# A change to a kernel

A Trainium2 kernel in Tile for eight cores. Each change is traced through the code before it is run; then its result is given, and at the end why.

## The inputs

From the reference program:

~~~python
kernel_name = 'mk_xattn_ffn_d1_seqx_r2_0ca223'
~~~

The reference program's inputs, by name, type and shape, before any split over the cores:

~~~text
x: bfloat16 [4, 1024, 1024]
ctx_1024: bfloat16 [4, 1024, 512]
L0_xattn_in_proj_w: bfloat16 [1024, 512]
L0_xattn_conv_w: bfloat16 [1024, 4]
L0_xattn_conv_b: bfloat16 [1024]
L0_xattn_x_proj_w: bfloat16 [64, 1024]
L0_xattn_dt_proj_w: bfloat16 [1024, 32]
L0_xattn_dt_proj_b: bfloat16 [1024]
L0_xattn_A_log: bfloat16 [1024, 16]
L0_xattn_D: bfloat16 [1024]
L0_ffn_W_base: bfloat16 [1024, 1024]
L0_ffn_b_base: bfloat16 [1024]
L0_ffn_W_router: bfloat16 [8, 1024]
L0_ffn_A_w: bfloat16 [8, 8, 1024]
L0_ffn_B_w: bfloat16 [8, 1024, 8]
~~~

## The kernel

This version passes the check below. Lines that stand in the diff are not repeated here, as marked.

~~~python
from contextlib import ExitStack
from concourse import mybir, bass
from concourse.libnrt import PhysicalAddress, get_dma_mask_from_physical, logical_to_physical_core_id
AF = mybir.ActivationFunctionType
ALU = mybir.AluOpType
# ... lines 6 to 13 stand in the diff
    b = ("core_a", "core_b")
    return {
        "x": (b, None, None),
        "ctx_1024": (b, None, None),
        "L0_xattn_in_proj_w": ("hbm", None),
        "L0_xattn_conv_w": ("hbm", None),
        "L0_xattn_conv_b": ("hbm",),
        "L0_xattn_x_proj_w": (None, "hbm"),
        "L0_xattn_dt_proj_w": ("hbm", None),
        "L0_xattn_dt_proj_b": ("hbm",),
        "L0_xattn_A_log": ("hbm", None),
        "L0_xattn_D": ("hbm",),
    }
def kernel(tc, ins, outs):
    with ExitStack() as ctx:
        _body(ctx, tc, ins, outs)
def _body(ctx, tc, ins, outs):
    nc = tc.nc
    out = outs[0]
    x = ins["x"]
    NCH = len(CHUNKS)
    TM = max(CHUNKS)
    pid = nc.sync.partition_id()
    pid2 = nc.partition_id(engines={ET.SP, ET.Pool})
    hs = nc.sync.snap(pid % 2)
    hn = nc.sync.snap(1 - hs)
    cst = ctx.enter_context(tc.sbuf_pool(name="cst", bufs=1))
    pa = ctx.enter_context(tc.sbuf_pool(name="pa", bufs=4))
    ph = ctx.enter_context(tc.sbuf_pool(name="ph", bufs=6))
    pc = ctx.enter_context(tc.sbuf_pool(name="pc", bufs=1))
    pw = ctx.enter_context(tc.sbuf_pool(name="pw", bufs=1))
    p2 = ctx.enter_context(tc.sbuf_pool(name="p2", bufs=2))
    psd = ctx.enter_context(tc.psum_pool(name="psd", bufs=2))
    psy = ctx.enter_context(tc.psum_pool(name="psy", bufs=2))
    psm = ctx.enter_context(tc.psum_pool(name="psm", bufs=2))
    def mm(out, lhsT, rhs, start, stop):
        nc.tensor.matmul(out, lhsT=lhsT, rhs=rhs, start=start, stop=stop, skip_group_check=True)
    ident = cst.tile([P, P], bf, name="ident")
    nc.gpsimd.memset(ident[:], 1.0)
    nc.gpsimd.affine_select(out=ident[:], in_=ident[:], pattern=[[1, P]], compare_op=ALU.is_equal,
                            fill=0.0, base=0, channel_multiplier=-1)
    ones = cst.tile([P, P], bf, name="ones")
    nc.vector.memset(ones[:], 1.0 / 1024.0)
    mhalf = cst.tile([P, 1], f32, name="mhalf")
    nc.vector.memset(mhalf[:], -0.5)
    ipn = ph.tile([P, 4, 512], bf, name="ipn", tag="h")
    nc.sync.dma_start(out=ipn[:], in_=ins["L0_xattn_in_proj_w"][:, :].rearrange("(j p) d -> p j d", p=P))
    ctxn = [ph.tile([P, 4, 512], bf, name=f"ctxn{g}", tag="h") for g in range(2)]
    for g in range(4):
        nc.sync.dma_start(out=ctxn[g // 2][:, (g % 2) * 2:(g % 2) * 2 + 2, :],
                          in_=ins["ctx_1024"][0, g * 256:(g + 1) * 256, :].rearrange("(j p) d -> p j d", p=P))
    cw16 = cst.tile([P, 4, 4], bf, name="cw16")
# ... lines 66 to 72 stand in the diff
    db16 = cst.tile([P, 4], bf, name="db16")
    nc.scalar.dma_start(out=db16[:], in_=ins["L0_xattn_dt_proj_b"][:].rearrange("(j p) -> p j", p=P))
    al16 = cst.tile([P, 4, 16], bf, name="al16")
# ... lines 76 to 98 stand in the diff
    for c in range(NCH):
        nb = CHUNKS[c] // 256
        for k in range(nb):
            blkof[(c, k)] = blk
            blk += 1
    def xnat_load(c, k):
        r0 = STARTS[c] + k * 128
        rows = bass.ds(hs * (CHUNKS[c] // 2) + r0, 128)
# ... lines 107 to 120 stand in the diff
    nc.vector.tensor_scalar(out=Af[:], in0=Aexp[:], scalar1=-1.0, scalar2=None, op0=ALU.mult)
    def evac(eng, out, in_):
        if eng == "A":
# ... lines 124 to 171 stand in the diff
    def z_silu(js):
        for j in js:
            nc.scalar.activation(out=sz[:, j, :], in_=sz[:, j, :], func=AF.Silu, scale=zrs[:, j:j + 1], bias=znb[:, j:j + 1])
# ... lines 175 to 294 stand in the diff
        for et in range(4):
            for n0 in range(0, 16, nn):
                PIECES.append((c, et, n0, nn))
    NP = len(PIECES)
    AT, HT, HP, PY = {}, {}, {}, {}
    def p_clear(i):
        if i >= NP:
            return
        c, et, n0, nn = PIECES[i]
        AT[i] = pa.tile([P, nn, CHUNKS[c]], f32, name="a", tag="a")
        nc.gpsimd.memset(AT[i][:, :, 0:1], 0.0)
    def p_exp(i):
        if i >= NP:
            return
# ... lines 309 to 315 stand in the diff
        c, et, n0, nn = PIECES[i]
        if c > 0 and n0 == 0:
            HP[(c, et)] = hp = p2.tile([P, 16], bf, name="hp", tag="hp")
# ... lines 319 to 325 stand in the diff
            HT[i] = ph.tile([P, nn, T], bf, name="h", tag="h")
        db = psd.tile([P, hn_, T], f32, name="db", tag="db")
# ... lines 328 to 335 stand in the diff
            out=HT[i][:, hf * hn_:(hf + 1) * hn_, :].rearrange("p n t -> p (n t)"),
            data0=AT[i][:, hf * hn_:(hf + 1) * hn_, :].rearrange("p n t -> p (n t)"),
            data1=db[:].rearrange("p n t -> p (n t)"), initial=0.0, op0=ALU.mult, op1=ALU.add)
    def p_mul(i):
        c, et, n0, nn = PIECES[i]
        T = CHUNKS[c]
        h = HT[i]
        if c < NCH - 1:
            nc.gpsimd.tensor_copy(out=S[c]["hl"][:, et, n0:n0 + nn].unsqueeze(2), in_=h[:, :, T - 1:T])
        eng = nc.vector if i in DVE_MUL else nc.gpsimd
        eng.tensor_tensor(out=h[:], in0=h[:], in1=S[c]["Cb"][:, n0:n0 + nn, :], op=ALU.mult)
    def p_sum(i):
        if not 0 <= i < NP:
            return
        c, et, n0, nn = PIECES[i]
# ... lines 351 to 357 stand in the diff
    def p_gate(i):
        if not 0 <= i < NP:
            return
        c, et, n0, nn = PIECES[i]
        T, c0 = CHUNKS[c], STARTS[c]
# ... lines 363 to 374 stand in the diff
    WS = {}
    def w_load(jp):
        half = jp // 2
        base = hs if half == 0 else hn
        r = bass.ds(base * 512 + (jp % 2) * 256, 256)
        WS[jp] = wn = ph.tile([P, 2, 1024], bf, name="wn", tag="h")
        for q, hv in ((0, hs), (1, hn)):
# ... lines 382 to 387 stand in the diff
            for k in range(4):
                for j in range(2):
                    nc.tensor.transpose(pt[:, k, j * P:(j + 1) * P], wn[:, j, (k2 * 4 + k) * P:(k2 * 4 + k + 1) * P], ident[:])
            evac("A", WT[:, k2 * 4:k2 * 4 + 4, jp * 256:(jp + 1) * 256], pt[:])
    def wr_load():
        WS["ran"] = ran = ph.tile([72, 1024], bf, name="ran", tag="h")
        for q, hv in ((0, hs), (1, hn)):
            nc.sync.dma_start(out=ran[0:8, q * 512:(q + 1) * 512], in_=ins["L0_ffn_W_router"][:, bass.ds(hv * 512, 512)])
            nc.sync.dma_start(out=ran[8:72, q * 512:(q + 1) * 512],
                              in_=ins["L0_ffn_A_w"][:, :, bass.ds(hv * 512, 512)].rearrange("e r d -> (e r) d"))
        WS["bwn"] = bwn = ph.tile([P, 8, 8, 8], bf, name="bwn", tag="h")
        for e in range(8):
            for q, hv in ((0, hs), (1, hn)):
                nc.sync.dma_start(out=bwn[:, q * 4:(q + 1) * 4, e, :],
                                  in_=ins["L0_ffn_B_w"][e, bass.ds(hv * 512, 512), :].rearrange("(j p) r -> p j r", p=P))
# ... lines 403 to 408 stand in the diff
            nc.tensor.transpose(pt[:, k, :], ran[:, k * P:(k + 1) * P], ident[0:72, 0:72])
        evac("A", WT[:, :, 1024:1096], pt[:])
        pt = psm.tile([64, 8, P], bf, name="ptb", tag="m")
        for ob in range(8):
# ... lines 413 to 418 stand in the diff
            for k in range(8):
                mm(pcs[:], ones[:], WT[:, k, g * 512:(g + 1) * 512], k == 0, k == 7)
            nc.scalar.activation(out=cs[:, g * 512:(g + 1) * 512], in_=pcs[0:1, :], func=AF.Copy, scale=1024.0)
        nc.sync.dma_start(out=Bw[65:66, :], in_=cs[:])
        pcs = psm.tile([P, 72], f32, name="pcs2", tag="m")
        for k in range(8):
# ... lines 425 to 436 stand in the diff
            for i in range(4):
# ... lines 438 to 445 stand in the diff
        for i in range(8):
            mm(pr[:, 0:73], x2[:, i, :], WT[:, i, 1024:1097], i == 0, False)
        for i in range(8):
            mm(pr[:, 73:74], sq[:, i, :], ones[:, 0:1], False, i == 7)
        ra = p2.tile([P, 74], f32, name="ra", tag="ra")
        nc.vector.tensor_copy(out=ra[:], in_=pr[:])
        nm = ra[:, 72:73]
        va = p2.tile([P, 2], f32, name="va", tag="va")
# ... lines 454 to 477 stand in the diff
        gs = p2.tile([P, 1], f32, name="gs", tag="gs")
# ... lines 479 to 494 stand in the diff
        for g in range(2):
            po = psm.tile([P, 512], f32, name="po2", tag="m")
# ... lines 497 to 562 stand in the diff
                p_exp(i + 2)
                p_carry(i + 1)
                p_scan(i, 0)
            p_sum(i - LAG)
            if i < NP:
                p_scan(i, 1)
                p_mul(i)
# ... lines 570 to 580 stand in the diff
~~~

## The check

Each version is built for the chip and then run in the instruction-level simulator with its race detector on. The run must end, and the outputs must be finite and agree with the reference within bounds. A version can fail by a data race, a semaphore race, a deadlock, NaN or inf, wrong values, a read of memory that it has not written, or a refusal by the build. The simulator fills memory that was never written with NaN and refuses most reads of bytes that still belong to an earlier tile. Tile gives a tile its slot at its first write; tiles of one tag take their slots in the order in which the code first writes them, while other ready work may be reordered; a deadlock over slots is found when the kernel is built. The race detector takes semaphore waits and drains, with what follows from them, as order. Queue order serves between TensorE's matmuls and transposes, except in the row-tile case below; on another engine it does not order a compute instruction's write after an earlier compute instruction's read, whatever the distance. It also counts as data races, when nothing orders them, two engines on one PSUM bank and 32-partition quadrant, reads included; two matmuls from different row tiles of one tiling mode into one bank and quadrant; and two Pool instructions in which different Q7 cores both read or both write the same 16 partitions, the cores being counted from each operand's start partition. A wait on an engine's compute instruction covers its earlier compute instructions. Most reads of SBUF or PSUM bytes last written under another tensor's name are refused, padding included.

## Change 1, to the kernel above

~~~diff
--- before.py
+++ after.py
@@ -6,8 +6,8 @@
 ET = mybir.EngineType
 bf = mybir.dt.bfloat16
 f32 = mybir.dt.float32
-CHUNKS = [256, 512, 256]
-STARTS = [0, 256, 768]
+CHUNKS = [512, 256, 256]
+STARTS = [0, 512, 768]
 L = 1024
 P = 128
 def input_shard_spec():
@@ -66,7 +66,7 @@
     nc.scalar.dma_start(out=cw16[:], in_=ins["L0_xattn_conv_w"][:, :].rearrange("(j p) k -> p j k", p=P))
     cb16 = cst.tile([P, 4], bf, name="cb16")
     nc.scalar.dma_start(out=cb16[:], in_=ins["L0_xattn_conv_b"][:].rearrange("(j p) -> p j", p=P))
-    xpn = cst.tile([64, 512], bf, name="xpn")
+    xpn = p2.tile([64, 512], bf, name="xpn", tag="ot")
     nc.scalar.dma_start(out=xpn[:], in_=ins["L0_xattn_x_proj_w"][:, :])
     dtn = cst.tile([P, 4, 32], bf, name="dtn")
     nc.scalar.dma_start(out=dtn[:], in_=ins["L0_xattn_dt_proj_w"][:, :].rearrange("(j p) r -> p j r", p=P))
@@ -76,23 +76,18 @@
     nc.scalar.dma_start(out=al16[:], in_=ins["L0_xattn_A_log"][:, :].rearrange("(j p) n -> p j n", p=P))
     D16 = cst.tile([P, 4], bf, name="D16")
     nc.scalar.dma_start(out=D16[:], in_=ins["L0_xattn_D"][:].rearrange("(j p) -> p j", p=P))
+    sz = cst.tile([P, 4, L], bf, name="sz")
+    for j in range(4):
+        nc.sync.dma_start(out=sz[:, j, :], in_=x[0, bass.ds(hs * 512 + j * P, P), :])
     ZR = P * 2048
-    ZMAP = [0, 1, 2, 3, 4, 5, 0, 1]
+    ZMAP = [0, 0, 0, 0, 0, 1, 2, 3]
     zer = ph.tile([P, 2048], bf, name="zer", tag="h")
     nc.gpsimd.memset(zer[:], 0.0)
-    zreg = []
-    for i in range(6):
-        zreg.append(nc.dram_tensor(f"zt{i}", [ZR + 2048], bf))
+    zreg = [nc.dram_tensor(f"zt{i}", [ZR + 2048], bf) for i in range(4)]
     zts = [zreg[k] for k in ZMAP]
-    cds = [nc.dram_tensor(f"cd{c}", [16, CHUNKS[c]], bf) for c in range(NCH)]
+    cds = nc.dram_tensor("cds", [16, L], bf)
     def zfill(i):
         nc.sync.dma_start(out=zreg[i][0:ZR].rearrange("(p f) -> p f", p=P), in_=zer[:])
-    zfill(0)
-    zfill(1)
-    sz = cst.tile([P, 4, L], bf, name="sz")
-    nc.sync.dma_start(out=sz[:], in_=x[0, bass.ds(hs * 512, 512), :].rearrange("(j p) t -> p j t", p=P))
-    for i in range(2, 6):
-        zfill(i)
     xnat = cst.tile([P, 4, 1024], bf, name="xnat")
     blk = 0
     blkof = {}
@@ -107,14 +102,10 @@
         b = blkof[(c, k)]
         nc.sync.dma_start(out=xnat[:, b, 0:512], in_=x[0, rows, bass.ds(hs * 512, 512)])
         nc.sync.dma_start(out=xnat[:, b, 512:1024], in_=x[0, rows, bass.ds(hn * 512, 512)])
-    cwf = cst.tile([P, 4, 4], f32, name="cwf")
-    nc.vector.tensor_copy(out=cwf[:], in_=cw16[:])
     cbf = cst.tile([P, 4], f32, name="cbf")
     nc.vector.tensor_copy(out=cbf[:], in_=cb16[:])
     dbf = cst.tile([P, 4], f32, name="dbf")
     nc.vector.tensor_copy(out=dbf[:], in_=db16[:])
-    Df = cst.tile([P, 4], f32, name="Df")
-    nc.vector.tensor_copy(out=Df[:], in_=D16[:])
     Aexp = cst.tile([P, 4, 16], f32, name="Aexp")
     nc.scalar.activation(out=Aexp[:], in_=al16[:], func=AF.Exp)
     Af = cst.tile([P, 4, 16], f32, name="Af")
@@ -124,48 +115,49 @@
             nc.scalar.activation(out=out, in_=in_, func=AF.Copy)
         else:
             nc.vector.tensor_copy(out=out, in_=in_)
+    cdg = cst.tile([P, 16, P], bf, name="cdg")
+    nc.gpsimd.affine_select(out=cdg[:], in_=cw16[:].rearrange("p j k -> p (j k)").unsqueeze(2).to_broadcast([P, 16, P]),
+                            pattern=[[0, 16], [1, P]], compare_op=ALU.is_equal, fill=0.0, base=0, channel_multiplier=-1)
+    Ddg = cst.tile([P, 4, P], bf, name="Ddg")
+    nc.gpsimd.affine_select(out=Ddg[:], in_=D16[:].unsqueeze(2).to_broadcast([P, 4, P]),
+                            pattern=[[0, 4], [1, P]], compare_op=ALU.is_equal, fill=0.0, base=0, channel_multiplier=-1)
     ipT = cst.tile([P, 4, 512], bf, name="ipT")
-    for dk in range(4):
-        pt = psm.tile([P, 512], bf, name="pt", tag="m")
-        for j in range(4):
-            nc.tensor.transpose(pt[:, j * P:(j + 1) * P], ipn[:, j, dk * P:(dk + 1) * P], ident[:])
-        evac("D", ipT[:, dk, :], pt[:])
-    ctxT = cst.tile([P, 4, L], bf, name="ctxT")
-    def ctx_tr(g):
+    def ip_tr():
+        pt = psd.tile([P, 4, 512], bf, name="pti", tag="db")
+        for dk in range(4):
+            for j in range(4):
+                nc.tensor.transpose(pt[:, dk, j * P:(j + 1) * P], ipn[:, j, dk * P:(dk + 1) * P], ident[:])
+            evac("A" if dk % 2 else "D", ipT[:, dk, :], pt[:, dk, :])
+    ctxT = pw.tile([P, 4, L], bf, name="ctxT", tag="wt")
+    def ctx_tr(g, e0, e1):
         for d2 in range(2):
             pt = psm.tile([P, 2, 2, P], bf, name="pt2", tag="m")
             for d in range(2):
                 dk = d2 * 2 + d
                 for j in range(2):
                     nc.tensor.transpose(pt[:, d, j, :], ctxn[g // 2][:, (g % 2) * 2 + j, dk * P:(dk + 1) * P], ident[:])
-            evac("A", ctxT[:, d2 * 2:d2 * 2 + 2, g * 256:(g + 1) * 256], pt[:].rearrange("p d j t -> p d (j t)"))
-    ctx_tr(0)
+            evac(e1 if d2 else e0, ctxT[:, d2 * 2:d2 * 2 + 2, g * 256:(g + 1) * 256], pt[:].rearrange("p d j t -> p d (j t)"))
     xpT = cst.tile([P, 4, 64], bf, name="xpT")
-    pt = psm.tile([P, 4, 64], bf, name="pt3", tag="m")
-    for j in range(4):
-        nc.tensor.transpose(pt[:, j, :], xpn[:, j * P:(j + 1) * P], ident[0:64, 0:64])
-    evac("A", xpT[:], pt[:])
     dtT = cst.tile([32, 512], bf, name="dtT")
-    pt = psm.tile([32, 512], bf, name="pt4", tag="m")
-    for j in range(4):
-        nc.tensor.transpose(pt[:, j * P:(j + 1) * P], dtn[:, j, :], ident[:])
-    evac("A", dtT[:], pt[:])
-    cdg = cst.tile([P, 4, 4, P], bf, name="cdg")
-    for j in range(4):
-        for k in range(4):
-            nc.vector.tensor_scalar(out=cdg[:, j, k, :], in0=ident[:], scalar1=cwf[:, j, k:k + 1], scalar2=None, op0=ALU.mult)
-    Ddg = cst.tile([P, 4, P], bf, name="Ddg")
-    for j in range(4):
-        nc.vector.tensor_scalar(out=Ddg[:, j, :], in0=ident[:], scalar1=Df[:, j:j + 1], scalar2=None, op0=ALU.mult)
+    def small_tr():
+        pt = psm.tile([P, 4, 64], bf, name="pt3", tag="m")
+        for j in range(4):
+            nc.tensor.transpose(pt[:, j, :], xpn[:, j * P:(j + 1) * P], ident[0:64, 0:64])
+        evac("D", xpT[:], pt[:])
+        pt = psm.tile([32, 512], bf, name="pt4", tag="m")
+        for j in range(4):
+            nc.tensor.transpose(pt[:, j * P:(j + 1) * P], dtn[:, j, :], ident[:])
+        evac("D", dtT[:], pt[:])
     zst = cst.tile([P, 4, 2, 6], f32, name="zst")
     zmv = cst.tile([P, 4, 2], f32, name="zmv")
     zrs = cst.tile([P, 4], f32, name="zrs")
     znb = cst.tile([P, 4], f32, name="znb")
-    def z_stats():
-        for j in range(4):
+    def z_stats(js):
+        for j in js:
             for k in range(2):
                 nc.vector.bn_stats(out=zst[:, j, k, :], in_=sz[:, j, k * 512:(k + 1) * 512])
             nc.vector.bn_aggr(out=zmv[:, j, :], in_=zst[:, j, :, :])
+    def z_fin():
         nc.vector.tensor_scalar(out=zrs[:], in0=zmv[:, :, 1], scalar1=1e-5, scalar2=None, op0=ALU.add)
         nc.gpsimd.tensor_tensor(out=zrs[:], in0=zrs[:], in1=mhalf[:, 0:1].to_broadcast([P, 4]), op=ALU.pow)
         nc.vector.scalar_tensor_tensor(out=znb[:], in0=zmv[:, :, 0], scalar=-1.0, in1=zrs[:], op0=ALU.mult, op1=ALU.mult)
@@ -175,120 +167,133 @@
     xdr = cst.tile([64, L], bf, name="xdr")
     ya = [cst.tile([P, 8, CHUNKS[c] // 2], bf, name=f"ya{c}") for c in range(NCH)]
     gat = nc.dram_tensor("gat", [4, L, 1024], bf)
-    WT = cst.tile([P, 8, 1097], bf, name="WT")
-    nc.gpsimd.memset(WT[:, :, 1096:1097], -1.0 / 1024.0)
+    WTH = {}
+    def wt_alloc():
+        WTH["w"] = WT = pw.tile([P, 8, 1097], bf, name="WT", tag="wt")
+        nc.gpsimd.memset(WT[:, :, 1096:1097], -1.0 / 1024.0)
     Bw = cst.tile([66, 1024], bf, name="Bw")
     CSb = cst.tile([P, 72], f32, name="CSb")
     nsend = 2 * sum(c // 256 for c in CHUNKS)
     cc = ctx.enter_context(tc.collective(
         replica_groups=[list(range(8))],
-        shared_outs=[xdr[:], gat[:, :, :]] + [t[:] for t in ya], sems=3 * NCH))
-    sem_x = cc.sems[0:NCH]
-    sem_y = cc.sems[NCH:2 * NCH]
-    sem_o = cc.sems[2 * NCH:3 * NCH]
+        shared_outs=[xdr[:], gat[:, :, :]] + [t[:] for t in ya], sems=3 + 2 * NCH + 1))
+    sem_x = cc.sems[0:3]
+    sem_y = cc.sems[3:3 + NCH]
+    sem_o = cc.sems[3 + NCH:]
     def dest(arm, peer):
         me = arm.logical % 8
         dphys = logical_to_physical_core_id(arm.logical - me + peer, arm.node_id_4 & 1, trn_type="TRN2")
         dpa = PhysicalAddress.from_phys(dphys)
         return dict(pid=dpa.pnc, routing_id=dpa.rid, dma_engine_mask=get_dma_mask_from_physical(arm.pa.phys, dphys))
     S = [dict() for _ in range(NCH)]
-    def fe_in(c, ets):
-        T, c0 = CHUNKS[c], STARTS[c]
-        s = S[c]
-        if 0 in ets:
-            s["xin"] = xin = ph.tile([P, 4, TM + 3], bf, name="xin", tag="h")
-            if c == 0:
-                nc.gpsimd.memset(xin[:, :, 0:3], 0.0)
-            else:
-                nc.gpsimd.tensor_copy(out=xin[:, :, 0:3], in_=S[c - 1]["halo"][:])
-        xin = s["xin"]
+    u = cst.tile([P, 4, L], bf, name="u")
+    dl = cst.tile([P, 4, L], bf, name="dl")
+    xT = cst.tile([P, 8, 512], bf, name="xT")
+    XI, XD, DU, DG = {}, {}, {}, {}
+    def fe_alloc(g):
+        XI[g] = xin = ph.tile([P, 4, 515], bf, name="xin", tag="h")
+        if g == 0:
+            nc.gpsimd.memset(xin[:, :, 0:3], 0.0)
+        else:
+            nc.gpsimd.tensor_copy(out=xin[:, :, 0:3], in_=halo[:])
+    halo = cst.tile([P, 4, 3], bf, name="halo")
+    def fe_in(g, o, N, ets, engs):
+        c0 = g * 512
         for et in ets:
-            pi = psm.tile([P, T], f32, name="pi", tag="m")
+            pi = psm.tile([P, N], f32, name="pi", tag="m")
             for dk in range(4):
-                mm(pi[:], ipT[:, dk, et * P:(et + 1) * P], ctxT[:, dk, c0:c0 + T], dk == 0, dk == 3)
-            evac("A", xin[:, et, 3:3 + T], pi[:])
-        if 3 in ets and c < NCH - 1:
-            s["halo"] = halo = p2.tile([P, 4, 3], bf, name="halo", tag="halo")
-            nc.gpsimd.tensor_copy(out=halo[:], in_=xin[:, :, T:T + 3])
-    def fe_conv(c, ets):
-        T, c0 = CHUNKS[c], STARTS[c]
-        s = S[c]
-        if 0 in ets:
-            s["u"] = pc.tile([P, 4, T], bf, name="u", tag=f"u{T}")
-        u, xin = s["u"], s["xin"]
+                mm(pi[:], ipT[:, dk, et * P:(et + 1) * P], ctxT[:, dk, c0 + o:c0 + o + N], dk == 0, dk == 3)
+            evac(engs[et % 2], XI[g][:, et, 3 + o:3 + o + N], pi[:])
+    def fe_halo():
+        nc.gpsimd.tensor_copy(out=halo[:], in_=XI[0][:, :, 512:515])
+    def fe_conv(g, o, N, ets):
+        c0 = g * 512 + o
         for et in ets:
-            pv = psm.tile([P, T], f32, name="pv", tag="m")
+            pv = psm.tile([P, N], f32, name="pv", tag="m")
             for k in range(4):
-                mm(pv[:], cdg[:, et, k, :], xin[:, et, k:k + T], k == 0, k == 3)
-            nc.scalar.activation(out=u[:, et, :], in_=pv[:], func=AF.Silu, bias=cbf[:, et:et + 1])
-    def fe_xd(c):
-        T, c0 = CHUNKS[c], STARTS[c]
-        u = S[c]["u"]
-        px = psm.tile([64, T], f32, name="px", tag="m")
+                mm(pv[:], cdg[:, et * 4 + k, :], XI[g][:, et, o + k:o + k + N], k == 0, k == 3)
+            nc.scalar.activation(out=u[:, et, c0:c0 + N], in_=pv[:], func=AF.Silu, bias=cbf[:, et:et + 1])
+    def fe_xd(g, o, N):
+        c0 = g * 512 + o
+        px = psm.tile([64, N], f32, name="px", tag="m")
         for et in range(4):
-            mm(px[:], xpT[:, et, :], u[:, et, :], et == 0, et == 3)
-        xd = p2.tile([64, TM], bf, name="xd", tag="xd", bufs=1)
-        evac("A", xd[:, 0:T], px[:])
-        S[c]["xd"] = xd
+            mm(px[:], xpT[:, et, :], u[:, et, c0:c0 + N], et == 0, et == 3)
+        if g not in XD:
+            XD[g] = p2.tile([64, 512], bf, name="xd", tag="xd", bufs=1)
+        evac("A", XD[g][:, o:o + N], px[:])
+    def fe_send(g, o, N, si):
+        c0 = g * 512 + o
         for arm in tc.SwitchCoreId([ET.Pool], n=256):
             me = arm.logical % 8
-            cc.remote_dma(xdr[:, c0:c0 + T], xd[:, 0:T], remote_sem=sem_x[c], **dest(arm, me ^ 1))
-    def fe_bc(c):
-        T, c0 = CHUNKS[c], STARTS[c]
-        nb = T // P
-        s = S[c]
-        xd = s["xd"]
-        cc.wait_inc(sem_x[c], 16, acquire=[xdr[:, c0:c0 + T]])
-        bc = p2.tile([64, TM], bf, name="bc", tag="bc", bufs=1)
-        nc.vector.tensor_tensor(out=bc[32:64, 0:T], in0=xd[32:64, 0:T], in1=xdr[32:64, c0:c0 + T], op=ALU.add)
-        diag = []
-        for j in range(nb):
-            zt = zts[c0 // P + j]
-            dst = zt[0:P * 2049].rearrange("(p f) -> p f", f=2049)[:, 0:2048].rearrange("p (n t) -> n p t", t=P)[:, :, 0]
-            nc.sync.dma_start(out=dst, in_=bc[32:48, j * P:(j + 1) * P])
-        for j in range(nb):
-            zt = zts[c0 // P + j]
-            dg = pc.tile([P, 2048], bf, name="dg", tag=f"dg{T}_{j}")
-            nc.sync.dma_start(out=dg[:], in_=zt[0:ZR].rearrange("(p f) -> p f", p=P))
-            diag.append(dg)
-        s["diag"] = diag
-        nc.sync.dma_start(out=cds[c][:, :], in_=bc[48:64, 0:T])
-        Cb = pc.tile([P, 16, T], bf, name="Cb", tag=f"Cb{T}")
-        nc.sync.dma_start(out=Cb[:], in_=cds[c][:, :].unsqueeze(0).to_broadcast([P, 16, T]))
-        s["Cb"] = Cb
-    def fe_dt(c):
-        T, c0 = CHUNKS[c], STARTS[c]
-        s = S[c]
-        xd, u = s["xd"], s["u"]
-        dl = pc.tile([P, 4, T], bf, name="dl", tag=f"dl{T}")
+            cc.remote_dma(xdr[:, c0:c0 + N], XD[g][:, o:o + N], remote_sem=sem_x[si], **dest(arm, me ^ 1))
+    def fe_recv(g, o, N, si):
+        c0 = g * 512 + o
+        cc.wait_inc(sem_x[si], 16, acquire=[xdr[:, c0:c0 + N]])
+    def fe_bsum(g):
+        c0 = g * 512
+        XD["bc"] = bc = p2.tile([64, 512], bf, name="bc", tag="bc", bufs=1)
+        nc.vector.tensor_tensor(out=bc[32:64, :], in0=XD[g][32:64, :], in1=xdr[32:64, c0:c0 + 512], op=ALU.add)
+    def fe_cst(g):
+        c0 = g * 512
+        nc.sync.dma_start(out=cds[:, c0:c0 + 512], in_=XD["bc"][48:64, :])
+    def fe_c(cs):
+        for c in cs:
+            T, cc0 = CHUNKS[c], STARTS[c]
+            S[c]["Cb"] = Cb = pc.tile([P, 16, T], bf, name="Cb", tag=["Cb0", "Cb1", "Cb0"][c])
+            q = 2048 // T
+            for n in range(0, 16, q):
+                nc.sync.dma_start(out=Cb[:, n:n + q, :], in_=cds[n:n + q, cc0:cc0 + T].unsqueeze(0).to_broadcast([P, q, T]))
+    def fe_bdma(js):
+        bc = XD["bc"]
+        for j in js:
+            dst = zts[j][0:P * 2049].rearrange("(p f) -> p f", f=2049)[:, 0:2048].rearrange("p (n t) -> n p t", t=P)[:, :, 0]
+            nc.sync.dma_start(out=dst, in_=bc[32:48, (j % 4) * P:(j % 4 + 1) * P])
+    def fe_bload(js):
+        for j in js:
+            DG[j] = dg = pc.tile([P, 2048], bf, name="dg", tag=f"dg{j % 6}")
+            nc.sync.dma_start(out=dg[:], in_=zts[j][0:ZR].rearrange("(p f) -> p f", p=P))
+    def fe_bsel():
+        pb = psm.tile([P, 4, 64], f32, name="pb", tag="m")
+        for j in range(4):
+            mm(pb[:, j, :], XD[0][:, j * P:(j + 1) * P], ident[0:64, 0:64], j == 0, False)
+            mm(pb[:, j, :], xdr[:, j * P:(j + 1) * P], ident[0:64, 0:64], False, True)
+        BT = p2.tile([P, 4, 16], bf, name="BT", tag="BT", bufs=1)
+        nc.vector.tensor_copy(out=BT[:], in_=pb[:, :, 32:48])
+        for j in range(4):
+            DG[j] = pc.tile([P, 2048], bf, name="dg", tag=f"dg{j}")
+        for n in range(0, 16, 8):
+            for j in range(4):
+                nc.gpsimd.affine_select(out=DG[j][:, n * P:(n + 8) * P].rearrange("p (n t) -> p n t", t=P),
+                                        in_=BT[:, j, n:n + 8].unsqueeze(2).to_broadcast([P, 8, P]),
+                                        pattern=[[0, 8], [1, P]], compare_op=ALU.is_equal, fill=0.0, base=0, channel_multiplier=-1)
+    def fe_dt(g, o, N):
+        c0 = g * 512 + o
         for et in range(4):
-            pd = psm.tile([P, T], f32, name="pd", tag="m")
-            mm(pd[:], dtT[:, et * P:(et + 1) * P], xd[0:32, 0:T], True, False)
-            mm(pd[:], dtT[:, et * P:(et + 1) * P], xdr[0:32, c0:c0 + T], False, True)
-            nc.scalar.activation(out=dl[:, et, :], in_=pd[:], func=AF.Softplus, bias=dbf[:, et:et + 1])
-        s["dl"] = dl
-        s["du"] = du = ph.tile([P, 4, TM], bf, name="du", tag="h")
+            pd = psm.tile([P, N], f32, name="pd", tag="m")
+            mm(pd[:], dtT[:, et * P:(et + 1) * P], XD[g][0:32, o:o + N], True, False)
+            mm(pd[:], dtT[:, et * P:(et + 1) * P], xdr[0:32, c0:c0 + N], False, True)
+            nc.scalar.activation(out=dl[:, et, c0:c0 + N], in_=pd[:], func=AF.Softplus, bias=dbf[:, et:et + 1])
+    def fe_du(g, o, N):
+        c0 = g * 512 + o
+        if g not in DU:
+            DU[g] = ph.tile([P, 4, 512], bf, name="du", tag="h")
         for et in range(4):
-            nc.vector.tensor_tensor(out=du[:, et, 0:T], in0=dl[:, et, :], in1=u[:, et, :], op=ALU.mult)
-    def fe_xT(c):
-        T = CHUNKS[c]
-        nb = T // P
-        s = S[c]
-        du, dl = s["du"], s["dl"]
-        s["xT"] = xT = pc.tile([P, nb, 512], bf, name="xT", tag=f"xT{T}")
-        for j0 in range(0, nb, 2):
-            pt = psm.tile([P, 2, 512], bf, name="ptx", tag="m")
-            for j in range(2):
-                for et in range(4):
-                    nc.tensor.transpose(pt[:, j, et * P:(et + 1) * P], du[:, et, (j0 + j) * P:(j0 + j + 1) * P], ident[:])
-            evac("A", xT[:, j0:j0 + 2, :], pt[:])
+            nc.vector.tensor_tensor(out=DU[g][:, et, o:o + N], in0=dl[:, et, c0:c0 + N], in1=u[:, et, c0:c0 + N], op=ALU.mult)
+    def fe_xT(g, j0, eng):
+        pt = psm.tile([P, 2, 512], bf, name="ptx", tag="m")
+        for j in range(2):
+            for et in range(4):
+                nc.tensor.transpose(pt[:, j, et * P:(et + 1) * P], DU[g][:, et, (j0 + j) * P:(j0 + j + 1) * P], ident[:])
+        evac(eng, xT[:, g * 4 + j0:g * 4 + j0 + 2, :], pt[:])
+    def fe_ac(c):
         if c > 0:
-            ac = p2.tile([P, 4, 16], f32, name="ac", tag="ac")
-            nc.vector.tensor_tensor(out=ac[:], in0=Af[:], in1=dl[:, :, 0:1].to_broadcast([P, 4, 16]), op=ALU.mult)
+            c0 = STARTS[c]
+            S[c]["ac"] = ac = p2.tile([P, 4, 16], f32, name="ac", tag="ac")
+            nc.vector.tensor_tensor(out=ac[:], in0=Af[:], in1=dl[:, :, c0:c0 + 1].to_broadcast([P, 4, 16]), op=ALU.mult)
             nc.scalar.activation(out=ac[:], in_=ac[:], func=AF.Exp)
-            s["ac"] = ac
-        s["hl"] = p2.tile([P, 4, 16], bf, name="hl", tag="hl")
-        s["yg"] = pw.tile([P, 2, 4, T // 2], bf, name="yg", tag="yg")
+    def sc_alloc(c):
+        S[c]["hl"] = p2.tile([P, 4, 16], bf, name="hl", tag="hl")
+        S[c]["yg"] = pw.tile([P, 2, 4, CHUNKS[c] // 2], bf, name="yg", tag="yg")
     PIECES = []
     for c in range(NCH):
         nn = 2048 // CHUNKS[c]
@@ -309,7 +314,7 @@
         c, et, n0, nn = PIECES[i]
         T = CHUNKS[c]
         for n in range(nn):
-            nc.scalar.activation(out=AT[i][:, n, 1:T], in_=S[c]["dl"][:, et, 1:T], func=AF.Exp, scale=Af[:, et, n0 + n:n0 + n + 1])
+            nc.scalar.activation(out=AT[i][:, n, 1:T], in_=dl[:, et, STARTS[c] + 1:STARTS[c] + T], func=AF.Exp, scale=Af[:, et, n0 + n:n0 + n + 1])
     def p_carry(i):
         if i >= NP:
             return
@@ -319,7 +324,6 @@
             nc.vector.tensor_tensor(out=hp[:], in0=S[c]["ac"][:, et, :], in1=S[c - 1]["hl"][:, et, :], op=ALU.mult)
     def p_scan(i, hf):
         c, et, n0, nn = PIECES[i]
-        s = S[c]
         T = CHUNKS[c]
         nb, hn_, per = T // P, nn // 2, 512 // T
         if hf == 0:
@@ -328,8 +332,8 @@
         for b in range(2):
             nA = n0 + hf * hn_ + b * per
             for j in range(nb):
-                mm(db[:, b * per:(b + 1) * per, j * P:(j + 1) * P], s["xT"][:, j, et * P:(et + 1) * P],
-                   s["diag"][j][:, nA * P:(nA + per) * P], j == 0, False)
+                mm(db[:, b * per:(b + 1) * per, j * P:(j + 1) * P], xT[:, STARTS[c] // P + j, et * P:(et + 1) * P],
+                   DG[STARTS[c] // P + j][:, nA * P:(nA + per) * P], j == 0, False)
             if c > 0:
                 mm(db[:, b * per:(b + 1) * per, 0:1], ident[:], HP[(c, et)][:, nA:nA + per].unsqueeze(2), False, True)
         nc.vector.tensor_tensor_scan(
@@ -351,7 +355,7 @@
         T = CHUNKS[c]
         if n0 == 0:
             PY[(c, et)] = py = psy.tile([P, T], f32, name="py", tag="y")
-            mm(py[:], Ddg[:, et, :], S[c]["u"][:, et, :], True, False)
+            mm(py[:], Ddg[:, et, :], u[:, et, STARTS[c]:STARTS[c] + T], True, False)
         py = PY[(c, et)]
         for n in range(nn):
             mm(py[:], ident[:], HT[i][:, n, :], False, n0 + n == 15)
@@ -363,12 +367,11 @@
         if n0 + nn == 16:
             nc.vector.tensor_tensor(out=S[c]["yg"][:, :, et, :], in0=PY[(c, et)][:].rearrange("p (a t) -> p a t", a=2),
                                     in1=sz[:, et, c0:c0 + T].rearrange("p (a t) -> p a t", a=2), op=ALU.mult)
-            if et == 3:
-                y_send(c)
-    def y_send(c):
-        T = CHUNKS[c]
+    def y_copy(c):
         yg = S[c]["yg"]
         nc.sync.dma_start(out=ya[c][:, 0:4, :], in_=yg[:, bass.ds(hs, 1), :, :].rearrange("p a e t -> p (a e) t"))
+    def y_send(c):
+        yg = S[c]["yg"]
         for arm in tc.SwitchCoreId([ET.Pool], n=256):
             me = arm.logical % 8
             cc.remote_dma(ya[c][:, 4:8, :], yg[:, 1 - me % 2, :, :], remote_sem=sem_y[c], **dest(arm, me ^ 1))
@@ -382,6 +385,7 @@
             nc.sync.dma_start(out=wn[:, :, q * 512:(q + 1) * 512],
                               in_=ins["L0_ffn_W_base"][r, bass.ds(hv * 512, 512)].rearrange("(j p) d -> p j d", p=P))
     def w_tr(jp):
+        WT = WTH["w"]
         wn = WS[jp]
         for k2 in range(2):
             pt = psm.tile([P, 4, 256], bf, name="ptw", tag="m")
@@ -403,6 +407,7 @@
         for q, hv in ((0, hs), (1, hn)):
             nc.sync.dma_start(out=Bw[64:65, q * 512:(q + 1) * 512], in_=ins["L0_ffn_b_base"][bass.ds(hv * 512, 512)].unsqueeze(0))
     def wr_tr():
+        WT = WTH["w"]
         ran, bwn = WS["ran"], WS["bwn"]
         pt = psm.tile([P, 8, 72], bf, name="ptr", tag="m")
         for k in range(8):
@@ -413,6 +418,7 @@
             nc.tensor.transpose(pt[:, ob, :], bwn[:, ob, :, :].rearrange("p e r -> p (e r)"), ident[:])
         nc.scalar.activation(out=Bw[0:64, :], in_=pt[:].rearrange("p a b -> p (a b)"), func=AF.Copy, scale=2.0)
     def w_cs():
+        WT = WTH["w"]
         cs = p2.tile([1, 1024], bf, name="cs", tag="ot")
         for g in range(2):
             pcs = psm.tile([P, 512], f32, name="pcs", tag="m")
@@ -425,12 +431,12 @@
             mm(pcs[:], ones[:], WT[:, k, 1024:1096], k == 0, k == 7)
         nc.scalar.activation(out=CSb[:], in_=pcs[:], func=AF.Copy, scale=1024.0)
     F = {}
-    def ffn_x2(c, k):
+    def ffn_x2(c, k, sqe="A"):
         b = blkof[(c, k)]
         f = F[(c, k)] = {}
         if k == 0:
             cc.wait_inc(sem_y[c], 16, acquire=[ya[c][:, 4:8, :]])
-        f["x2"] = x2 = p2.tile([P, 8, P], bf, name="x2", tag="x2", bufs=1)
+        f["x2"] = x2 = p2.tile([P, 8, P], bf, name="x2", tag="x2", bufs=2)
         f["sq"] = sq = p2.tile([P, 8, P], bf, name="sq", tag="sq", bufs=1)
         for g in range(2):
             pp = psm.tile([P, 4, P], f32, name="pp", tag="m")
@@ -438,8 +444,12 @@
                 mm(pp[:, i, :], xnat[:, b, (g * 4 + i) * P:(g * 4 + i + 1) * P], ident[:], i == 0, False)
             mm(pp[:], ident[:], ya[c][:, g * 4:(g + 1) * 4, k * P:(k + 1) * P], False, True)
             evac("A", x2[:, g * 4:(g + 1) * 4, :], pp[:])
-            nc.vector.tensor_tensor(out=sq[:, g * 4:(g + 1) * 4, :], in0=x2[:, g * 4:(g + 1) * 4, :], in1=x2[:, g * 4:(g + 1) * 4, :], op=ALU.mult)
-    def ffn_rt(c, k):
+            if sqe == "A":
+                nc.scalar.activation(out=sq[:, g * 4:(g + 1) * 4, :], in_=pp[:], func=AF.Square)
+            else:
+                nc.vector.tensor_tensor(out=sq[:, g * 4:(g + 1) * 4, :], in0=x2[:, g * 4:(g + 1) * 4, :], in1=x2[:, g * 4:(g + 1) * 4, :], op=ALU.mult)
+    def ffn_pr(c, k):
+        WT = WTH["w"]
         f = F[(c, k)]
         x2, sq = f["x2"], f["sq"]
         pr = psm.tile([P, 74], f32, name="pr", tag="m")
@@ -454,24 +464,28 @@
         nc.vector.scalar_tensor_tensor(out=va[:, 0:1], in0=nm, scalar=nm, in1=ra[:, 73:74], op0=ALU.mult, op1=ALU.subtract)
         nc.vector.tensor_scalar(out=va[:, 0:1], in0=va[:, 0:1], scalar1=0.0, scalar2=-1.0, op0=ALU.min, op1=ALU.mult)
         nc.vector.tensor_scalar(out=va[:, 0:1], in0=va[:, 0:1], scalar1=1e-5, scalar2=None, op0=ALU.add)
-        rs = va[:, 1:2]
-        nc.gpsimd.tensor_tensor(out=rs, in0=va[:, 0:1], in1=mhalf[:], op=ALU.pow)
         lc = p2.tile([P, 72], f32, name="lc", tag="lc")
         nc.vector.scalar_tensor_tensor(out=lc[:], in0=CSb[:], scalar=nm, in1=ra[:, 0:72], op0=ALU.mult, op1=ALU.add)
         m8 = p2.tile([P, 8], f32, name="m8", tag="m8")
         nc.vector.max(out=m8[:], in_=lc[:, 0:8])
         gw = p2.tile([P, 8], f32, name="gw", tag="gw")
         nc.vector.tensor_scalar(out=gw[:], in0=lc[:, 0:8], scalar1=m8[:, 0:1], scalar2=None, op0=ALU.subtract)
-        nc.scalar.activation(out=gw[:], in_=gw[:], func=AF.Exp, scale=rs)
-        f["gw"], f["m8"], f["lc"], f["rs"], f["nm"] = gw, m8, lc, rs, nm
-    def ffn_g(c, k):
+        f["gw"], f["m8"], f["lc"], f["rs"], f["nm"], f["va"] = gw, m8, lc, va[:, 1:2], nm, va
+    def ffn_rs(c, k):
         f = F[(c, k)]
-        f["t1"] = t1 = p2.tile([P, 1024], bf, name="t1", tag="sq", bufs=1)
-        for g in range(2):
-            po = psm.tile([P, 512], f32, name="po", tag="m")
-            for i in range(8):
-                mm(po[:], f["x2"][:, i, :], WT[:, i, g * 512:(g + 1) * 512], i == 0, i == 7)
-            nc.scalar.activation(out=t1[:, g * 512:(g + 1) * 512], in_=po[:], func=AF.Copy, scale=f["rs"])
+        nc.gpsimd.tensor_tensor(out=f["rs"], in0=f["va"][:, 0:1], in1=mhalf[:], op=ALU.pow)
+    def ffn_exp(c, k):
+        f = F[(c, k)]
+        nc.scalar.activation(out=f["gw"][:], in_=f["gw"][:], func=AF.Exp, scale=f["rs"])
+    def ffn_g(c, k, g):
+        WT = WTH["w"]
+        f = F[(c, k)]
+        if g == 0:
+            f["t1"] = p2.tile([P, 1024], bf, name="t1", tag="t1", bufs=1)
+        po = psm.tile([P, 512], f32, name="po", tag="m")
+        for i in range(8):
+            mm(po[:], f["x2"][:, i, :], WT[:, i, g * 512:(g + 1) * 512], i == 0, i == 7)
+        nc.scalar.activation(out=f["t1"][:, g * 512:(g + 1) * 512], in_=po[:], func=AF.Copy, scale=f["rs"])
     def ffn_gate(c, k):
         f = F[(c, k)]
         gw, m8, lc, rs, nm = f["gw"], f["m8"], f["lc"], f["rs"], f["nm"]
@@ -479,16 +493,18 @@
         nc.vector.scalar_tensor_tensor(out=gw[:], in0=lc[:, 0:8], scalar=m8[:, 1:2], in1=gw[:], op0=ALU.is_ge, op1=ALU.mult, accum_out=gs[:])
         nc.vector.reciprocal(out=gs[:], in_=gs[:])
         nc.vector.tensor_tensor(out=gs[:], in0=gs[:], in1=rs, op=ALU.mult)
-        hg = p2.tile([P, 66], bf, name="hg", tag="hg")
+        f["hg"] = hg = p2.tile([P, 66], bf, name="hg", tag="hg")
         nc.vector.memset(hg[:, 64:65], 1.0)
         nc.vector.tensor_tensor(out=hg[:, 65:66], in0=nm, in1=rs, op=ALU.mult)
         nc.vector.scalar_tensor_tensor(out=hg[:, 0:64].rearrange("p (e r) -> p e r", r=8), in0=lc[:, 8:72].rearrange("p (e r) -> p e r", r=8),
                                        scalar=gs[:, 0:1], in1=gw[:].unsqueeze(2).to_broadcast([P, 8, 8]), op0=ALU.mult, op1=ALU.mult)
+    def ffn_aug(c, k):
+        f = F[(c, k)]
         pg = psm.tile([66, P], bf, name="pg", tag="m")
-        nc.tensor.transpose(pg[:], hg[:], ident[:])
+        nc.tensor.transpose(pg[:], f["hg"][:], ident[:])
         f["aug"] = aug = p2.tile([66, P], bf, name="aug", tag="aug")
         evac("A", aug[:], pg[:])
-    def ffn_out(c, k):
+    def ffn_out(c, k, eng):
         f = F[(c, k)]
         b = blkof[(c, k)]
         f["ot"] = ot = p2.tile([P, 1024], bf, name="ot", tag="ot")
@@ -497,66 +513,108 @@
             mm(po[:], ident[:], xnat[:, b, g * 512:(g + 1) * 512], True, False)
             for i in range(4):
                 mm(po[:, i * P:(i + 1) * P], ya[c][:, g * 4 + i, k * P:(k + 1) * P], ident[:], False, False)
+            if eng == "A":
+                mm(po[:], ident[:], f["t1"][:, g * 512:(g + 1) * 512], False, False)
             mm(po[:], f["aug"][:], Bw[:, g * 512:(g + 1) * 512], False, True)
-            nc.vector.tensor_tensor(out=ot[:, g * 512:(g + 1) * 512], in0=po[:], in1=f["t1"][:, g * 512:(g + 1) * 512], op=ALU.add)
-    def o_send(c):
+            if eng == "A":
+                evac("A", ot[:, g * 512:(g + 1) * 512], po[:])
+            else:
+                nc.vector.tensor_tensor(out=ot[:, g * 512:(g + 1) * 512], in0=po[:], in1=f["t1"][:, g * 512:(g + 1) * 512], op=ALU.add)
+    def o_send(c, k):
         Tt = CHUNKS[c] // 2
         for arm in tc.SwitchCoreId([ET.Pool], n=256):
             me = arm.logical % 8
             bb, hh = me // 2, me % 2
-            for k in range(Tt // P):
-                r0 = STARTS[c] + hh * Tt + k * P
-                for q in range(2):
-                    col = (q ^ hh) * 512
-                    cc.remote_dma(gat[bb, r0:r0 + P, col:col + 512], F[(c, k)]["ot"][:, q * 512:(q + 1) * 512],
-                                  remote_sem=sem_o[c], **dest(arm, 0))
+            r0 = STARTS[c] + hh * Tt + k * P
+            for q in range(2):
+                col = (q ^ hh) * 512
+                cc.remote_dma(gat[bb, r0:r0 + P, col:col + 512], F[(c, k)]["ot"][:, q * 512:(q + 1) * 512],
+                              remote_sem=sem_o[blkof[(c, k)]], **dest(arm, 0))
     def store(c):
         T, c0 = CHUNKS[c], STARTS[c]
         with tc.If(pid2 == 0):
-            cc.wait_inc(sem_o[c], 2 * (T // 256) * (4 * 16 + 4 * 8), acquire=[gat[:, c0:c0 + T, :]])
+            for k in range(T // 256):
+                cc.wait_inc(sem_o[blkof[(c, k)]], 2 * (4 * 16 + 4 * 8), acquire=[gat[:, c0:c0 + T, :]])
             nc.sync.dma_start(out=out[:, c0:c0 + T, :], in_=gat[:, c0:c0 + T, :])
     DVE_MUL = {NP - 1}
     LAG = 3
+    def ffn_steps(hk, s0, c, k):
+        for d, fs in [(0, [lambda: ffn_x2(c, k)]),
+                      (1, [lambda: ffn_pr(c, k), lambda: ffn_rs(c, k)]),
+                      (2, [lambda: ffn_g(c, k, 0), lambda: ffn_exp(c, k)]),
+                      (3, [lambda: ffn_g(c, k, 1), lambda: ffn_gate(c, k)]),
+                      (4, [lambda: ffn_aug(c, k)]),
+                      (5, [lambda: ffn_out(c, k, "A")]),
+                      (6, [lambda: o_send(c, k)])]:
+            hk.setdefault(s0 + d, []).extend(fs)
+    AD = "AD"
     hooks = {
-        0: [lambda: z_silu([0, 1, 2, 3]), lambda: ctx_tr(1)],
-        1: [lambda: ctx_tr(2), lambda: ctx_tr(3)],
-        2: [lambda: fe_in(1, [0, 1]), lambda: fe_in(1, [2, 3])],
-        3: [lambda: fe_conv(1, [0, 1, 2, 3]), lambda: fe_xd(1)],
-        4: [lambda: fe_bc(1), lambda: xnat_load(0, 0)],
-        5: [lambda: fe_dt(1), lambda: fe_xT(1)],
-        6: [lambda: w_load(0), lambda: w_load(1)],
-        7: [lambda: w_tr(0)],
-        8: [lambda: w_tr(1), lambda: w_load(2), lambda: w_load(3)],
-        9: [lambda: w_tr(2)],
-        10: [lambda: w_tr(3)],
-        11: [lambda: wr_load()],
-        12: [lambda: wr_tr(), lambda: xnat_load(1, 0), lambda: xnat_load(1, 1), lambda: xnat_load(2, 0)],
-        13: [lambda: w_cs(), lambda: fe_in(2, [0, 1])],
-        14: [lambda: fe_in(2, [2, 3]), lambda: fe_conv(2, [0, 1, 2, 3]), lambda: fe_xd(2)],
-        15: [lambda: ffn_x2(0, 0)],
-        16: [lambda: ffn_rt(0, 0), lambda: fe_bc(2)],
-        17: [lambda: ffn_g(0, 0), lambda: ffn_gate(0, 0)],
-        18: [lambda: ffn_out(0, 0), lambda: o_send(0)],
-        19: [lambda: fe_dt(2), lambda: fe_xT(2)],
-        22: [lambda: store(0)],
-        27: [lambda: ffn_x2(1, 0)],
-        28: [lambda: ffn_rt(1, 0), lambda: ffn_g(1, 0), lambda: ffn_gate(1, 0)],
-        29: [lambda: ffn_out(1, 0), lambda: ffn_x2(1, 1)],
-        30: [lambda: ffn_rt(1, 1), lambda: ffn_g(1, 1), lambda: ffn_gate(1, 1)],
-        31: [lambda: ffn_out(1, 1), lambda: o_send(1)],
+        0: [lambda: fe_alloc(1), lambda: fe_in(1, 0, 512, [0], "AA")],
+        1: [lambda: fe_in(1, 0, 512, [1], "AA")],
+        2: [lambda: fe_in(1, 0, 512, [2], "AA")],
+        3: [lambda: fe_in(1, 0, 512, [3], "AA"), lambda: wt_alloc(), lambda: xnat_load(0, 0)],
+        4: [lambda: fe_conv(1, 0, 512, [0, 1, 2, 3]), lambda: z_silu([0, 1, 2, 3]), lambda: fe_xd(1, 0, 512)],
+        5: [lambda: fe_send(1, 0, 512, 2), lambda: w_load(0)],
+        6: [lambda: fe_recv(1, 0, 512, 2), lambda: w_load(1)],
+        7: [lambda: fe_bsum(1), lambda: fe_bdma([4, 5, 6, 7]), lambda: fe_bload([4, 5]), lambda: fe_cst(1), lambda: fe_c([1]), lambda: fe_dt(1, 0, 512), lambda: w_tr(0)],
+        8: [lambda: fe_du(1, 0, 512), lambda: w_load(2), lambda: w_tr(1)],
+        9: [lambda: fe_xT(1, 0, "A"), lambda: fe_xT(1, 2, "A"), lambda: w_load(3)],
+        10: [lambda: fe_ac(1), lambda: fe_ac(2), lambda: w_tr(2), lambda: xnat_load(0, 1)],
+        11: [lambda: w_tr(3), lambda: wr_load()],
+        13: [lambda: wr_tr()],
+        14: [lambda: w_cs()],
+        15: [lambda: sc_alloc(1)],
+        17: [],
+        18: [lambda: y_copy(0), lambda: xnat_load(1, 0), lambda: xnat_load(2, 0)],
+        19: [lambda: y_send(0), lambda: fe_bload([6, 7]), lambda: fe_c([2])],
+        23: [lambda: sc_alloc(2)],
+        26: [lambda: y_copy(1)],
+        27: [lambda: y_send(1)],
     }
-    with tc.manual_schedule(engines={ET.Activation, ET.Pool, ET.DVE, ET.PE}):
-        fe_in(0, [0, 1, 2, 3])
-        fe_conv(0, [0, 1, 2, 3])
-        fe_xd(0)
-        z_stats()
-        fe_bc(0)
-        fe_dt(0)
-        fe_xT(0)
+    ffn_steps(hooks, 21, 0, 0)
+    ffn_steps(hooks, 24, 0, 1)
+    ffn_steps(hooks, 29, 1, 0)
+    hooks.setdefault(32, []).append(lambda: store(0))
+    fe_c_state = {}
+    with tc.manual_schedule(engines={ET.Activation, ET.Pool, ET.DVE, ET.PE, ET.SP}):
+        ip_tr()
+        ctx_tr(0, "D", "A")
+        small_tr()
+        fe_alloc(0)
+        fe_in(0, 0, 256, [0, 1, 2, 3], AD)
+        ctx_tr(1, "D", "A")
+        fe_conv(0, 0, 256, [0, 1, 2, 3])
+        fe_xd(0, 0, 256)
+        fe_send(0, 0, 256, 0)
+        fe_in(0, 256, 256, [0, 1, 2, 3], "DD")
+        fe_halo()
+        fe_conv(0, 256, 256, [0, 1, 2, 3])
+        fe_xd(0, 256, 256)
+        fe_send(0, 256, 256, 1)
+        z_stats([0, 1])
+        fe_recv(0, 0, 256, 0)
+        fe_dt(0, 0, 256)
+        fe_du(0, 0, 256)
+        fe_xT(0, 0, "D")
+        fe_recv(0, 256, 256, 1)
+        fe_bsel()
+        fe_bsum(0)
+        fe_cst(0)
+        fe_c([0])
+        fe_dt(0, 256, 256)
+        fe_du(0, 256, 256)
+        fe_xT(0, 2, "D")
+        sc_alloc(0)
         for i in range(3):
             p_clear(i)
         p_exp(0)
         p_exp(1)
+        ctx_tr(2, "D", "D")
+        ctx_tr(3, "D", "D")
+        for i in range(4):
+            zfill(i)
+        z_stats([2, 3])
+        z_fin()
         for i in range(NP + LAG):
             if i < NP:
                 p_clear(i + 3)
@@ -570,11 +628,20 @@
             p_gate(i - LAG)
             for hk in hooks.get(i, []):
                 hk()
-        ffn_x2(2, 0)
-        ffn_rt(2, 0)
-        ffn_g(2, 0)
+        y_copy(2)
+        y_send(2)
+        for d in range(35, 40):
+            for hk in hooks.get(d, []):
+                hk()
+        ffn_x2(2, 0, "D")
+        ffn_pr(2, 0)
+        ffn_rs(2, 0)
+        ffn_exp(2, 0)
+        ffn_g(2, 0, 0)
         ffn_gate(2, 0)
-        ffn_out(2, 0)
-        o_send(2)
+        ffn_aug(2, 0)
+        ffn_g(2, 0, 1)
+        ffn_out(2, 0, "D")
+        o_send(2, 0)
         store(1)
         store(2)
~~~

### Trace

1. Hunks in order.
 - CHUNKS becomes [512,256,256].
 - `xpn` moves to p2 tag "ot".
 - `sz` loads per row block. Four `zreg` replace six, under a new `ZMAP`, and one `cds` [16,1024] replaces three.
 - `cdg`/`Ddg` are built by Pool `affine_select`. `ip_tr` uses psd tag "db". `ctxT` and `WT` share pw tag "wt".
 - Semaphores: 3 for x, 3 for y, 4 for o.
 - The front end is split by group, offset and width; `u`, `dl`, `xT`, `halo` live in cst. `fe_bsel` builds DG[0..3] on chip.
 - Tags Cb0, dg0 and dg1 are reused.
 - The FFN is split into steps; x2 gets bufs=2 and `t1` its own tag. `o_send` runs per block and `store` waits per block.
 - A new hook table is used, and SP joins the manual schedule.

2. Pieces. T=512 gives nn=4 and 16 pieces (0..15); T=256 gives nn=8 and 8 pieces each (16..23, 24..31). NP=32, and the loop runs i=0..34. Hooks 35..39 run afterwards by `for d in range(35, 40)`, so `o_send(1,0)` at 29+6=35 is not lost.

3. Tag "h", six slots. Before the loop: ipn, ctxn0, ctxn1, zer, xin0, du0 make exactly six, and all have their last use (`ctx_tr(3)`, `zfill(3)`, `fe_xT(0, 2)`) before the loop's first HT. In the loop, HT[i] is written before `p_sum(i - LAG)`, so four HT are live at that point and three in the hooks.
 - Hooks 0 to 4: xin1 is held, 4+1.
 - Hooks 5, 6: wn0, wn1. Iteration 7: 4+2=6. `w_tr(0)` then frees wn0.
 - Hook 8: du1 and wn2 are written before `w_tr(1)`: 3 HT + wn1 + du1 + wn2 = 6. Iteration 9: 4+du1+wn2=6.
 - Hook 9: `fe_xT` frees du1, then wn3. Iteration 10: 6.
 - Hook 11: wn3 is freed, then ran and bwn; iterations 12 and 13 hold 6, freed by `wr_tr` at 13.
 Never seven, so code order gives no cycle.

4. Other slots.
 - "a": AT[i+3] is cleared after AT[i-1]'s last scan; four live.
 - "yg", one slot: does yg(1) overwrite yg(0) before it is sent? `sc_alloc(1)` at 15 only names it; the first write is piece 17's gate at i=20, after `y_send(0)` at 19. yg(2) is written by piece 25's gate at i=28, after `y_send(1)` at 27.
 - "wt": ctxT's last reader is `fe_in(1, 0, 512, [3], "AA")`, directly before `wt_alloc()`.
 - "t1": in hook 26 the list order is `y_copy(1)`, `ffn_out(0,0)`, `ffn_g(0,1,0)`, so the old t1 is read first. The t1 of (1,0) at 31 follows `ffn_out(0,1)` at 29.
 - "ot": xpn, cs, ot(0,0) at 26, ot(0,1) at 29, ot(1,0) at 34 after `o_send(0,0)` at 27, ot(2,0) after `o_send(0,1)` at 30.
 - "x2": the third is written at 29; the first is last read at 24. "sq": pr(0,0) at 22 precedes its rewrite at 24.

5. Reused scan operands. DG[6], DG[7] take dg0, dg1, and Cb of chunk 2 takes Cb0. The last readers are `p_scan(15)` and `p_mul(15)`; the loads are in hook 19, the first new reads at i=24. DG[4], DG[5] and Cb1 load in hook 7 for i=16. `dl` of group 1 is written in hook 7, and `p_exp(16)` runs at i=14. `ac` is made at 10, and `p_carry(16)` at i=15 has hl for et=0 from pieces 0..3.

6. DRAM diagonal. `ZMAP` sends j=4..7 to zt0..zt3; all four are filled before the loop. The address p*2049+n*128 peaks at 260223+1920=262143, the last element of ZR. In row width 2048 that is column n*128+p, as the diagonal needs. j=0..3 no longer use DRAM. `cds[:, 512:1024]` is written by `fe_cst(1)` before `fe_c([1])` and `fe_c([2])`.

7. `fe_bsel`. lhsT is [64,128] and rhs [64,64], so out is [128,64], four of them in 1 KiB of one bank. Does a start only at j=0 lose anything? `first_mm` clears the whole bank's bits, so j=1..3 find clear bits, overwrite, and the xdr matmul adds. K=64 from partition 0 in every case, so no second row tile. Columns 32:48 are B. `affine_select` keeps t-p==0, giving DG[j][p, n*128+p]=B[n, j*128+p], like step 6. n=0 and n=8 fill all 2048 columns. Its operands are SBUF only and start at partition 0, so each Q7 core keeps its own partitions. `cdg[:, et * 4 + k, :]` matches "(j k)".

8. Front-end edges. The first half writes xin 3:259, and `fe_conv(0,0,256)` reads 0..258. The second half reads 256..514, written to 514. `halo` takes 512:515 and `fe_alloc(1)` copies it. `fe_in(1)` reads ctxT 512:1024, written by `ctx_tr(2)`, `ctx_tr(3)`. XD[1] is first written at hook 4, after group 0's last use. `bc` is read only on partitions 32:64, where it is written.

9. PSUM. psd 2×2 banks, psy 2, psm 2: eight. `pti` is 4 KiB, its two banks. dk=0 and dk=1 share a bank, evacuated by VectorE and ScalarE; could those reads collide? Tile serializes any same-bank pair of two engines within a tensor. In `ffn_x2` with "A" both reads of `pp` are ScalarE; with "D" VectorE reads `x2` in SBUF.

10. Semaphores. Each sem_x gets one send of 16 and one wait. `cc.sems[6:]` has 4 entries for blkof 0..3. Before, T=512 waited 2*2*96; now each block waits 192 on its own semaphore. The first of `store(0)`'s two waits names all of chunk 0, but the DMA follows both. Sends precede waits: fe_send 5/recv 6, y_send 19/x2 21, 27/29, o_send 27 and 30/store 32. Core 0's wait at 32 needs partners at 30, which need nothing of core 0 later than its own `y_send(1)` at 27: no ring.

11. Reads before writes. xnat(0,0) loads at 3, (0,1) at 10, (1,0) and (2,0) at 18; uses are at 21, 24, 29 and the end. `z_fin` precedes `z_silu` at 4, and the first gate is at i=6. `ffn_rs` writes `rs` before `ffn_exp`. With "A", `ffn_out` adds t1 by an identity matmul, within the open accumulation; with "D", by VectorE, so once either way.

12. SBUF, bytes per partition, 32-byte padding.
 - cst: 66240, with u+dl+xT 24576, sz, xnat and the ya tiles 8192 each.
 - pa 32768. ph 6×4128=24768. pc 24576+24576=49152.
 - pw 17568+4096=21664.
 - p2: x2 4096, ot 4096, sq and t1 2048 each, xd and bc 1024 each, small ones 3264: 17600.
 Sum 212192. The Trainium skill puts usable space at about 208 KiB, 212992. That leaves at most about 800 bytes. The old kernel by the same count is 211168, so growth is 1024. It fits, though tightly; anything the builder reserves unseen is not printed.

13. Weighing. No fault follows from the printed lines. The riskiest new access is the reload of dg0/dg1 and Cb0, closed by its place in hook 19 after the reads at i=15; the exact fill of tag "h" in hook 8 closes at six. The remaining doubt is the margin of at most about 800 bytes. The forecast is a pass.

Verdict before the run: it passes the check (chance of passing: 77 in 100).

### Result

The version passed the check.

## Why change 1 passed

A near version deadlocked:

~~~text
concourse.bass_interp.DeadlockException: Deadlock detected!
Tile t1_2864 (needed by I-2874, InstActivation from kernel.py::488) is waiting for a slot of tag 't1' (without tag= or offset=, a tile's tag is its name) of pool 'p2' (bufs=1); all of that tag's slots are held by t1_2767.
Tile po_2920 (needed by I-2921, InstMatmult from kernel.py::50) is waiting for a slot of tag 'm' of pool 'psm' (bufs=2); all of that tag's slots are held by pg_2916, po_2865.
If the tiles on a line above must be live at the same time, raise bufs= for their tag or give some of them another tag.
[cut]
~~~

From that version to this one:

~~~diff
--- before.py
+++ after.py
@@ -573,7 +573,7 @@
     }
     ffn_steps(hooks, 21, 0, 0)
-    ffn_steps(hooks, 22, 0, 1)
+    ffn_steps(hooks, 24, 0, 1)
     ffn_steps(hooks, 29, 1, 0)
-    hooks.setdefault(31, []).append(lambda: store(0))
+    hooks.setdefault(32, []).append(lambda: store(0))
     fe_c_state = {}
     with tc.manual_schedule(engines={ET.Activation, ET.Pool, ET.DVE, ET.PE, ET.SP}):
~~~

The place that decided the near version is the single `t1` slot, `tag="t1", bufs=1`. `ffn_g(c, k, 0)` writes a new `t1`. With "A", the last read of the old one is the identity matmul on `f["t1"]` in `ffn_out`. ScalarE and TensorE are under `manual_schedule`, so instructions keep the written order.

Here `ffn_steps(hooks, 24, 0, 1)` puts `ffn_g(0, 1, 0)` in hook 26. `ffn_steps(hooks, 21, 0, 0)` put `ffn_out(0, 0, "A")` earlier in that same list, so the old `t1` is read first.

With start 22, `ffn_g(0, 1, 0)` fell in hook 24, two hooks before that read. I-2874, which needs `t1_2864`, waited for the slot held by `t1_2767`. Its `po`, likely `po_2865`, could not be drained. `pg_2916`, likely `ffn_aug(0, 0)`, needs an evacuation queued behind I-2874 on ScalarE. Both "m" slots stayed held, so `po_2920`, likely in `ffn_g(0, 1, 1)` of hook 25, stalled TensorE before hook 26.

The message states the slot rule; the code gives the order. Moving `store(0)` from 31 to 32 has no part in that cycle. A build deadlock gives no program, so nothing reaches a chip.

The trace in hindsight. Step 4 decided it: "so the old t1 is read first" is the very order whose loss deadlocked the near version. The recount gives the same pieces, hook numbers, six "h" slots, eight banks, 192 per block, and 212192 bytes against 211168 before.

Step 12 left open what the builder reserves unseen; the pass settles that the build has room. It also settles the exact fill of tag "h" in step 3, since a slot deadlock is found at the build, and, for the simulator only, the shared bank of `pti` in step 9. Step 13 ranked the dg0/dg1 and Cb0 reload and the space margin above the `t1` order, though the near run shows that a start two hooks earlier breaks that order and deadlocks.

To carry over. When software-pipelined steps are re-spaced under a manual schedule, check for each single-slot tag that the next writer is listed after the old tile's last reader, also within one hook's list, and that no PSUM drain queues behind a blocked writer.
